# Gated cross-attention layer followed by a top-two mixture-of-experts feed-forward block

A Trainium2 kernel in raw Bass, and a series of changes to it. Each change is traced through the code, then its result is given.

The five engine queues run separate programs that are ordered only by semaphores. `token_loop` pipelines sixteen tiles of 128 tokens through normalisation, attention, a second normalisation, a shared feed-forward part and routing, while `gpsimd` scatters each routed row twice into `rows_dram`. `expert_loop` then walks 39 slot tiles with a four-deep gather ring and the tile's expert row in a register; its middle steps are a runtime `Fori` of three turns. Most matrix products are split into a high and a low part that pass through shared PSUM banks. At the end the expert results are read back as two planes, weighted, added to `x_sb` on `vector` for the first twelve tiles and, for the last four, summed in PSUM on `tensor` and copied to `x_sb` by `scalar`, and stored.

## The inputs

The reference program's inputs, by name, type and shape:

~~~text
x: float32 [2, 1024, 256]
ctx_1024: float32 [2, 64, 256]
g_xattn: float32 [1]
g_ffn: float32 [1]
L0_xattn_Wq: float32 [256, 16, 64]
L0_xattn_bq: float32 [16, 64]
L0_xattn_Wk: float32 [256, 16, 64]
L0_xattn_bk: float32 [16, 64]
L0_xattn_Wv: float32 [256, 16, 64]
L0_xattn_bv: float32 [16, 64]
L0_xattn_Wo: float32 [16, 64, 256]
L0_xattn_bo: float32 [256]
L0_ffn_W_gate_router: float32 [256, 8]
L0_ffn_expert_bias: float32 [8]
L0_ffn_Wg: float32 [8, 256, 192]
L0_ffn_Wu: float32 [8, 256, 192]
L0_ffn_Wd: float32 [8, 192, 256]
L0_ffn_Wg_s: float32 [256, 192]
L0_ffn_Wu_s: float32 [256, 192]
L0_ffn_Wd_s: float32 [192, 256]
~~~

## The kernel

This version passes the check below. Parts that the changes do not touch are left out, as marked.

~~~python
from contextlib import ExitStack
import concourse.bass as bass
from concourse import mybir
F32 = mybir.dt.float32
F32R = mybir.dt.float32r
I32 = mybir.dt.int32
U32 = mybir.dt.uint32
ALU = mybir.AluOpType
ACT = mybir.ActivationFunctionType
AX_X = mybir.AxisListType.X
P = 128
B, SEQ, D = 2, 1024, 256
KV = 64
H, DH = 16, 64
HP = H // 2
HK = H * KV
KC = D // P
E, F = 8, 192
FH = F // 2
FA = P
FB = F - FA
TOKENS = B * SEQ
T = TOKENS // P
TB = SEQ // P
TOPK = 2
SLOT_TILES = (TOKENS * TOPK + E * (P - 1)) // P
Q = SLOT_TILES + 1
RING = 4
TURNS = 2
ROW = D + 4
REGION = T
PAD_TILE = E * REGION
BATCHES = [(0, 3), (3, 6), (6, 9), (9, 12), (12, 14), (14, 15), (15, 16)]
FIRST = 6
NB = 12
PLANE = 4
KEEP = 8
LN_EPS = 1e-5
ROUTE_EPS = 1e-20
FAR = 8192.0
BIG = 3.0e38
def flamingo_layer(nc, x, ctx_kv, g_xattn, g_ffn, Wq, bq, Wk, bk, Wv, bv, Wo, bo,
                   W_router, expert_bias, Wg, Wu, Wd, Wg_s, Wu_s, Wd_s, out):
    stack = ExitStack()
    with stack:
        def sb(name, shape, dt=F32):
            return stack.enter_context(nc.sbuf_tensor(name, shape, dt))
        def sem(name):
            return stack.enter_context(nc.semaphore(name))
        x_sb = sb("x_sb", [P, T, D])
        folded = ExitStack()
        AB_hi, AB_lo = [folded.enter_context(nc.sbuf_tensor(name, [P, B, 2, KC * HK], F32R)) for name in ("AB_hi", "AB_lo")]
# ... lines 53 to 146 left out
        def fb(name, shape, dt=F32):
            return fold.enter_context(nc.sbuf_tensor(name, shape, dt))
# ... lines 149 to 167 left out
        CHUNKS = T // 2
        bank = [stack.enter_context(nc.psum_tensor(f"bank{i}", [P, 512], F32)) for i in range(2, 8)]
        scores_ps = stack.enter_context(nc.psum_tensor("scores_ps", [P, HK], F32))
# ... lines 171 to 186 left out
        rows_dram = nc.dram_tensor("rows_dram", [(PAD_TILE + 1) * P, ROW], F32, kind="Internal").ap()
        routed_dram = nc.dram_tensor("routed_dram", [TOPK * TOKENS, D], F32, kind="Internal").ap()
# ... lines 189 to 209 left out
        pads_put = sem("pads_put")
        filled = [sem(f"filled{s}") for s in range(REGION - FIRST + 1)]
        tile_row_done = sem("tile_row_done")
        tile_src_done = sem("tile_src_done")
        wd_hi_done = sem("wd_hi_done")
        wd_lo_done = sem("wd_lo_done")
        wd_lo_late = sem("wd_lo_late")
        sct_idx_done = sem("sct_idx_done")
        gathered = [sem(f"gathered{k}") for k in range(RING)]
        scattered = [sem(f"scattered{k}") for k in range(RING)]
        gT_done = sem("gT_done")
        gT_hi_done = sem("gT_hi_done")
        gT_lo_done = sem("gT_lo_done")
# ... lines 223 to 229 left out
        ycopy_done = sem("ycopy_done")
        low_turns_done = sem("low_turns_done")
        plane0_loaded = [sem(f"plane0_loaded{c}") for c in range(T // PLANE)]
        plane1_loaded = [sem(f"plane1_loaded{c}") for c in range(T // PLANE)]
        weights_done = sem("weights_done")
        diag_done = sem("diag_done")
        tail_summed = sem("tail_summed")
        tail_copied = sem("tail_copied")
        chunk_turns_done = sem("chunk_turns_done")
        plane0_added = sem("plane0_added")
        plane1_added = sem("plane1_added")
        late_read = sem("late_read")
        const_step = sem("const_step")
        const_half = sem("const_half")
        gates_done = sem("gates_done")
# ... lines 245 to 299 left out
        NG = 2
        GC = HP // NG
        FOLD_JOBS = HP // 2
        B_BANKS = [bank[i] for i in (0, 1, 2, 4, 5)]
        def token_loop(step, between=lambda t: None):
            for t in range(-3, T):
                between(t)
                step(t, t % 2)
        def expert_loop(eng, step):
            turns = (SLOT_TILES - 5 - 2 * RING) // (TURNS * RING)
            for j in range(-4, 2 * RING):
                step(j, j % (TURNS * RING), None)
            with eng.Fori(0, turns) as i:
                for k in range(TURNS * RING):
                    step(TURNS * RING * (i + 1) + k, k, i)
            for j in range(TURNS * RING * (turns + 1), SLOT_TILES + 2):
                step(j, j % (TURNS * RING), None)
        def fold_bank(j):
            return bank[j][:, :] if j < 6 else scores_ps[:, (j - 6) * 512:(j - 5) * 512]
        def fold_ps(j):
            return fold_bank(j).rearrange("q (m b k) -> q b m k", b=B, k=KV)
        def fold_cols(ap, j):
            return ap[:, :, 4 * KV * j:4 * KV * (j + 1)].rearrange("q b (m k) -> q b m k", k=KV)
        def in_tiles(j):
            return not isinstance(j, int) or 0 <= j < SLOT_TILES
        def ring_turn(j, k, i, ahead):
            return (j + ahead) // RING if i is None else TURNS * i + (2 + (k + ahead) // RING)
        def inside(t):
            return 0 <= t < T
        def after(eng, s, n):
            if not isinstance(n, int) or n > 0:
                eng.wait_ge(s, n)
        def store(eng, c):
            b, t = c // (TB // 2), 2 * c % TB
            eng.dma_start(out[b, t * P:(t + 2) * P, :].rearrange("(t p) d -> p t d", p=P),
                          x_sb[:, 2 * c:2 * c + 2, :]).then_inc(out_stored, 16)
        def load_plane(eng, k, t, n, loaded):
            rows = routed_dram[t * TOPK * P:(t + n) * TOPK * P, :].rearrange("(t p k) d -> p t k d", p=P, k=TOPK)
            eng.dma_start(plane[k][:, t:t + n, :], rows[:, :, k, :]).then_inc(loaded, 16)
# ... lines 339 to 345 left out
        def fill_next(eng, s):
            areas = rows_dram[0:PAD_TILE * P, :].rearrange("(e s p) d -> s p e d", s=REGION, p=P)
            eng.dma_start(areas[FIRST - 1 + s], pad_rows[:, :].unsqueeze(1).to_broadcast([P, E, ROW])).then_inc(filled[s], 16)
        block = stack.enter_context(nc.Block())
        @block.sync
        def _(sp):
# ... lines 352 to 362 left out
            sp.dma_start(expert_b[:, :], expert_bias.partition_broadcast(P)).then_inc(ld_misc, 16)
            sp.dma_start(x_sb[:, 0:TB, :], x[0].rearrange("(t p) d -> p t d", p=P)).then_inc(ld_x[0], 16)
            sp.dma_start(Wv_sb[:, :, :], Wv.rearrange("(k p) h f -> p k (h f)", p=P)).then_inc(ld_vo, 16)
            sp.dma_start(Wo_sb[:, :, :], Wo.rearrange("(c p) f d -> (p f) c d", p=2)).then_inc(ld_vo, 16)
            sp.dma_start(raw_sh[:, :, 0:F], Wg_s.rearrange("(k p) f -> p k f", p=P)).then_inc(ld_sh, 16)
            sp.dma_start(raw_sh[:, :, F:2 * F], Wu_s.rearrange("(k p) f -> p k f", p=P)).then_inc(ld_sh, 16)
            sp.dma_start(raw_sh[:, :, 2 * F:], W_router.rearrange("(k p) e -> p k e", p=P)).then_inc(ld_sh, 16)
            sp.dma_start(raw_ds[:, :, :], Wd_s.rearrange("(k p) d -> p k d", p=FH)).then_inc(ld_sh, 16)
            sp.dma_start(x_sb[:, TB:T, :], x[1].rearrange("(t p) d -> p t d", p=P)).then_inc(ld_x[1], 16)
            fill_first(sp)
            sp.wait_ge(B_done, HP)
# ... lines 374 to 383 left out
            for n in range(4):
                if n < 2:
                    sp.wait_ge(w_lo_done, E - 1 + n)
                else:
                    sp.wait_ge(wd_lo_done, n - 1)
                sp.dma_start(raw_d[n % 2][:, :, 0, :], Wd[2 * n:2 * n + 2, 0:FA, :].rearrange("e p d -> p e d")).then_inc(ld_d[n % 2], 16)
                for p in range(2):
                    sp.dma_start(raw_d[n % 2][p * FB:(p + 1) * FB, :, 1, :],
                                 Wd[2 * n:2 * n + 2, FA:F, :].rearrange("e p d -> p e d")).then_inc(ld_d[n % 2], 16)
                fill_next(sp, E - 1 + n)
            src_regs = [sp.alloc_register(f"src{r}") for r in range(RING)]
            sources = []
            turns, late_turns = [], []
            def turn_values(row):
                return [sp.value_load(row[:, r:r + 1], min_val=16 * (TOKENS // P // RING), max_val=16 * (SLOT_TILES // RING + 1))
                        for r in range(RING)]
            sp.wait_ge(tile_src_done, 1)
            for r in range(KEEP):
                sp.wait_ge(rows_put[r], 16 * TOPK * T // KEEP)
            sp.wait_ge(pads_put, 16)
            def expert_step(j, k, i):
                n = j + RING
                if k % RING == 0 and in_tiles(n):
                    sp.load(src_regs, tile_src[0:1, bass.ds(n, RING)])
                    sources[:] = [sp.snap(r, min_val=0, max_val=PAD_TILE * P) for r in src_regs]
                if in_tiles(n):
                    after(sp, sct_idx_done, j + 1)
                    sp.dma_start(xg[k % RING][:, :], rows_dram[bass.ds(sources[k % RING], P), :]).then_inc(gathered[k % RING], 16)
                if isinstance(j, int) and j == 3:
                    sp.wait_ge(low_turns_done, 1)
                    turns[:] = turn_values(low_turns[0:1, :])
                if isinstance(j, int) and 4 <= j < 4 + T // PLANE:
                    sp.wait_ge(chunk_turns_done, 1)
                    late_turns.append(turn_values(chunk_turns[0:1, j - 4, :]))
            expert_loop(sp, expert_step)
            for r in range(RING):
                sp.wait_ge(scattered[r], turns[r])
            for c in range(T // PLANE):
                load_plane(sp, 0, c * PLANE, PLANE, plane0_loaded[c])
            sp.wait_ge(late_added, NB)
            for c in range(T // PLANE):
                for r in range(RING):
                    sp.wait_ge(scattered[r], late_turns[c][r])
                load_plane(sp, 1, c * PLANE, PLANE, plane1_loaded[c])
            for c in range(4, NB // 2):
                sp.wait_ge(plane1_added, 2 * (c + 1))
                store(sp, c)
            for r in range(RING):
                sp.wait_ge(scattered[r], 16 * len(range(r, SLOT_TILES, RING)))
            sp.wait_ge(out_stored, 16 * (T // 2))
        @block.gpsimd
        def _(pool):
# ... lines 436 to 457 left out
            nc.gpsimd.iota(pair_row[:, :], [[TOPK * P, T]], base=0, channel_multiplier=TOPK,
                           allow_small_or_imprecise_dtypes=True).then_inc(const_route, 1)
            nc.gpsimd.memset(pad_rows[:, D + TOPK:D + TOPK + 1], FAR).then_inc(pad_ready, 1)
            nc.gpsimd.iota(before[:, :, :], [[-1, E], [1, E]], base=0, channel_multiplier=0,
                           allow_small_or_imprecise_dtypes=True).then_inc(const_route, 1)
# ... lines 463 to 479 left out
                nc.gpsimd.tensor_scalar(shift1[:, ts], shift1[:, ts], -1.0, 1.0, ALU.mult, ALU.add).then_inc(ln1_step, 1)
                pool.wait_ge(ln1_step, 4 * b + 4)
            norm_factors(0)
            def between(t):
                if t == -1:
                    norm_factors(1)
            def put_rows(t, pair):
                if t == 0:
                    pool.wait_ge(filled[0], 16 * E)
                if t >= FIRST:
                    pool.wait_ge(filled[t - FIRST + 1], 16)
                for k in pair:
                    pool.wait_ge(xn2_done, t + 1)
                    nc.gpsimd.indirect_dma_start(rows_dram[:, :], bass.IndirectOffsetOnAxis(ap=slot_i[:, t, k:k + 1], axis=0),
                                                 xn2[:, t % KEEP, :], None).then_inc(rows_put[t % KEEP], 16)
            def put_tile(t, pair=range(TOPK)):
                b = [t < z for _, z in BATCHES].index(True)
                pool.wait_ge(slot_done, b + 1)
                pool.wait_ge(payload_done, b + 1)
                put_rows(t, pair)
            def second_norm(w):
                pool.wait_ge(mv2_done, w + 1)
                after(pool, xn2_done, w)
                nc.gpsimd.tensor_tensor(ve2[:, :], mv2[:, 1:2], eps_col[:, :], ALU.add).then_inc(ln2_step, 1)
                nc.gpsimd.tensor_tensor(neg_mean2[:, :], mv2[:, 0:1], minus_one[:, :], ALU.mult).then_inc(ln2_step, 1)
                pool.wait_ge(ln2_step, 4 * w + 1)
                nc.gpsimd.tensor_tensor(rstd2[:, :], ve2[:, :], minus_half[:, 0:1], ALU.pow).then_inc(ln2_step, 1)
                pool.wait_ge(ln2_step, 4 * w + 3)
                nc.gpsimd.tensor_tensor(shift2[:, :], neg_mean2[:, :], rstd2[:, :], ALU.mult).then_inc(ln2_step, 1)
            def step(t, q):
                w, m = t - 1, t + 1
                if inside(w):
                    second_norm(w)
                if 6 <= t < T - 2:
                    put_tile(t - 6)
                if t == T - 3:
                    put_tile(8)
                if t == T - 1:
                    put_tile(9, [1])
                    put_tile(10)
                if inside(m):
                    pool.wait_ge(inv_done, m + 1)
                    pr = prob[1 - q][:, :].rearrange("p (h k) -> p h k", k=KV)
                    nc.gpsimd.tensor_tensor(pr, pr, row_inv[:, :].unsqueeze(2).to_broadcast([P, H, KV]),
                                            ALU.mult).then_inc(norm_done, 1)
                if 2 <= t < 2 + E:
                    e = t - 2
                    pool.wait_ge(w_hi_done, e + 1)
                    nc.gpsimd.tensor_tensor(W_lo[:, KC * e:KC * (e + 1), :], raw_w[q],
                                            W_hi[:, KC * e:KC * (e + 1), :].bitcast(F32), ALU.subtract).then_inc(w_lo_done, 1)
                if 2 + E <= t < 4 + E:
                    n = t - 2 - E
                    part = slice(4 * n, 4 * n + 4)
                    pool.wait_ge(wd_hi_done, n + 1)
                    nc.gpsimd.tensor_tensor(Wd_lo[:, part, :], raw_d[n % 2][:, :, :, :].rearrange("p e k d -> p (e k) d"),
                                            Wd_hi[:, part, :].bitcast(F32), ALU.subtract).then_inc(wd_lo_done, 1)
                if t == T - 2:
                    put_tile(9, [0])
            token_loop(step, between)
            second_norm(T - 1)
            put_tile(11)
            for t in range(BATCHES[4][0], T):
                put_tile(t)
            def late_add(z):
                pool.wait_ge(late_read, z + 1)
                nc.gpsimd.tensor_tensor(x_sb[:, z, :], late_out[:, z, :], x_sb[:, z, :], ALU.add).then_inc(late_added, 1)
            def expert_step(j, k, i):
                s = j - 2
# ... lines 548 to 559 left out
        def _(act):
# ... lines 561 to 580 left out
            def between(t):
                if t == -2:
                    act.wait_ge(ld_sh, 64)
                    nc.scalar.activation(Wsh_hi[:, :, :], raw_sh[:, :, :], ACT.Copy).then_inc(wsh_hi_done, 1)
                    nc.scalar.activation(Wds[:, :, :], raw_ds[:, :, :], ACT.Copy, scale=half_tgf[0:FH, 0:1]).then_inc(wsh_hi_done, 1)
                if t == 0:
                    act.wait_ge(const_route, 10)
                    nc.scalar.activation(upper[:, :], upper_f, ACT.Copy).then_inc(upper_done, 1)
                if t == 3:
                    act.wait_ge(ln1_step, 8)
# ... lines 591 to 596 left out
            def second_norm(w):
                act.wait_ge(ln2_step, 4 * w + 4)
                after(act, rows_put[w % KEEP], 16 * TOPK * (w // KEEP))
                nc.scalar.activation(xn2[:, w % KEEP, D + TOPK:D + TOPK + 1], pair_row[:, w:w + 1], ACT.Copy)
                nc.scalar.activation(xn2[:, w % KEEP, 0:D], x_sb[:, w, :], ACT.Identity,
                                     scale=rstd2[:, 0:1], bias=shift2[:, 0:1]).then_inc(xn2_done, 1)
            def high_xn2(w, q):
                act.wait_ge(x2T_done, w + 1)
                after(act, h_done, w - 1)
                nc.scalar.activation(xn2T_hi[q][:, :, :], xT_ps[:, 0:D].rearrange("p (k s) -> p k s", k=KC),
                                     ACT.Copy).then_inc(x2T_hi_done, 1)
            def late_hidden(z):
                act.wait_ge(lhT_ps_done, z + 1)
                after(act, late_done, z - 1)
                nc.scalar.activation(lhT[z % 2][:, :, :], lhT_ps[z][0:FH, 0:2 * P].rearrange("p (k s) -> p k s", k=2),
                                     ACT.Copy).then_inc(lhT_done, 1)
            def step(t, q):
                u, v, m, w, n = t + 2, t - 2, t + 1, t - 1, t + 3
                folding = t == -1
                scores_first = t < 2
                def exponentials():
                    act.wait_ge(sub_done, m + 1)
                    nc.scalar.activation(prob[1 - q][:, :], prob[1 - q][:, :], ACT.Exp).then_inc(exp_done, 1)
                if inside(m) and not scores_first:
                    exponentials()
                if inside(u):
# ... lines 623 to 653 left out
                if 2 + E <= t < 6 + E:
# ... lines 655 to 657 left out
                    act.wait_ge(scores_done, TB)
                    nc.scalar.activation(Wd_hi[:, 4 * n:4 * n + 4, :], raw_d[n % 2][:, :, :, :].rearrange("p e k d -> p (e k) d"), ACT.Copy).then_inc(wd_hi_done, 1)
            token_loop(step, between)
            def late_copy(z):
                act.wait_ge(late_done, z + 1)
                nc.scalar.activation(late_out[:, z, :], late_ps[z][:, 0:D], ACT.Copy).then_inc(late_read, 1)
            gates_of_shared(T - 2)
            second_norm(T - 1)
# ... lines 666 to 675 left out
            def expert_step(j, k, i):
# ... lines 677 to 695 left out
                    nc.scalar.activation(hT_hi[:, :, :], ehT_ps[(k + 1) % 2][:, 0:2 * P].rearrange("p (k s) -> p k s", k=2),
                                         ACT.Copy).then_inc(ehT_hi_done, 1)
                if in_tiles(c):
                    act.wait_ge(ey_done, c + 1)
                    after(act, scattered[kc], 16 * ring_turn(j, k, i, -2))
                    nc.scalar.activation(y_sb[kc][:, :], ey_ps[k % 2][:, 0:D], ACT.Copy).then_inc(ycopy_done, 1)
                n = j - (SLOT_TILES - 2 * (T - NB) + 1) if isinstance(j, int) else -1
                if 0 <= n < 2 * (T - NB):
                    if n == 0:
                        act.wait_ge(weights_done, 1)
                        act.wait_ge(const_step, 5)
                    nc.scalar.activation(diag[n], ident[:, :], ACT.Copy, scale=weight[:, NB + n // 2, n % 2:n % 2 + 1]).then_inc(diag_done, 1)
            expert_loop(act, expert_step)
            late_hidden(NB + 3)
            for c in range(4):
                act.wait_ge(plane1_added, 2 * (c + 1))
                store(act, c)
            for z in range(NB, T):
                act.wait_ge(tail_summed, z - NB + 1)
                nc.scalar.activation(x_sb[:, z, :], late_ps[z][:, 0:D], ACT.Copy).then_inc(tail_copied, 1)
                if z % 2:
                    act.wait_ge(tail_copied, z - NB + 1)
                    store(act, z // 2)
        @block.vector
        def _(dve):
# ... lines 721 to 741 left out
            def norm_stats(b):
                dve.wait_ge(ld_x[b], 16)
                for t in range(b * TB, (b + 1) * TB):
                    nc.vector.bn_stats(stats1[:, t, :], x_sb[:, t, :]).then_inc(stats1_done, 1)
                for t in range(b * TB, (b + 1) * TB):
                    dve.wait_ge(stats1_done, t + 1)
                    nc.vector.bn_aggr(mv1[:, t, :], stats1[:, t, :]).then_inc(mv1_done, 1)
            norm_stats(0)
            for kc in range(KC):
                for j in range(FOLD_JOBS):
                    n = kc * FOLD_JOBS + j
                    dve.wait_ge(A_hi_done, n + 1)
                    nc.vector.tensor_tensor(fold_cols(A_lo[:, :, kc, :], j), fold_ps(n),
                                            fold_cols(A_hi[:, :, kc, :], j).bitcast(F32), ALU.subtract).then_inc(A_done, 1)
            norm_stats(1)
            def finish_v():
# ... lines 758 to 767 left out
            def B_low(pairs):
                for c in pairs:
                    dve.wait_ge(B_hi_done, c + 1)
                    nc.vector.scalar_tensor_tensor(out=B_lo[:, :, c, :],
                                                   in0=B_BANKS[c % 5][:, :].rearrange("p (b d) -> p b d", b=B),
                                                   scalar=tgate[:, 0:1], in1=B_hi[:, :, c, :].bitcast(F32),
                                                   op0=ALU.mult, op1=ALU.subtract).then_inc(B_done, 1)
            def shared_low():
                dve.wait_ge(wsh_hi_done, 1)
                nc.vector.tensor_tensor(Wsh_lo[:, :, :], raw_sh[:, :, :], Wsh_hi[:, :, :].bitcast(F32),
                                        ALU.subtract).then_inc(wsh_done, 1)
            dve.wait_ge(gates_done, 2)
            dve.wait_ge(const_step, 5)
            steps = [0]
            def chain(ins):
                steps[0] += 1
                ins.then_inc(route_step, 1)
                dve.wait_ge(route_step, steps[0])
            def choose(b):
                a, z = BATCHES[b]
                g = z - a
                part = score_at[:, 0:g * E].rearrange("p (t e) -> p t e", e=E)
                first = e_at[:, 0:g * TOPK].rearrange("p (t k) -> p t k", k=TOPK)
                dve.wait_ge(logit_done, z)
                chain(nc.vector.tensor_scalar(part, exp_neg[:, a:z, :], 1.0, None, ALU.add))
                chain(nc.vector.reciprocal(part, part))
                chain(nc.vector.tensor_tensor(choice[:, 0:g, :], part,
                                              expert_b[:, :].unsqueeze(1).to_broadcast([P, g, E]), ALU.add))
                for t in range(g):
                    largest = nc.vector.max(top[:, t, :], choice[:, t, :])
                chain(largest)
                for t in range(g):
                    index = nc.vector.max_index(top_e[:, t, :], top[:, t, :], choice[:, t, :])
                chain(index)
                nc.vector.tensor_tensor(first[:, :, 0], top_e[:, 0:g, 0], top_e[:, 0:g, 1], ALU.min)
                chain(nc.vector.tensor_tensor(first[:, :, 1], top_e[:, 0:g, 0], top_e[:, 0:g, 1], ALU.max))
                chain(nc.vector.tensor_tensor(hot[:, a:z, :, :], iota_e[:, :].unsqueeze(1).unsqueeze(1).to_broadcast([P, g, TOPK, E]),
                                              first.unsqueeze(3).to_broadcast([P, g, TOPK, E]), ALU.is_equal))
                r = a % KEEP
                n = min(g, KEEP - r)
                after(dve, rows_put[(z - 1) % KEEP], 16 * TOPK * ((z - 1) // KEEP))
                put = nc.vector.tensor_copy(xn2[:, r:r + n, D:D + TOPK], first[:, 0:n, :])
                if n < g:
                    put = nc.vector.tensor_copy(xn2[:, 0:g - n, D:D + TOPK], first[:, n:g, :])
                put.then_inc(payload_done, 1)
                with nc.allow_low_precision(reason="sums of zeros and ones"):
                    nc.vector.tensor_reduce(mask[:, a:z, :], hot[:, a:z, :, :].rearrange("p t k e -> p t e k"),
                                            AX_X, ALU.add).then_inc(mask_done, 1)
            def place(b, last=False):
                a, z = BATCHES[b]
                g = z - a
                rank = rank_at[:, 0:g * E].rearrange("p (t e) -> p t e", e=E)
                dve.wait_ge(rank_ps_done, b + 1)
                chain(nc.vector.tensor_tensor(hot_val[:, a:z, :, :], hot[:, a:z, :, :],
                                              rank.unsqueeze(2).to_broadcast([P, g, TOPK, E]), ALU.mult))
                with nc.allow_low_precision(reason="row numbers, whole and under 2 ** 15"):
                    nc.vector.tensor_reduce(slot_i[:, a:z, :], hot_val[:, a:z, :, :], AX_X, ALU.add).then_inc(slot_done, 1)
                if last:
                    return
                dve.wait_ge(mask_done, b + 1)
                chain(nc.vector.tensor_reduce(part_ps, mask[:, a:z, :].bitcast(F32).rearrange("p t e -> p e t"), AX_X, ALU.add))
                nc.vector.tensor_tensor(carry[:, :], part_ps, carry[:, :].bitcast(F32), ALU.add).then_inc(carry_done, 1)
                dve.wait_ge(carry_done, b + 2)
            def tables():
# ... lines 832 to 855 left out
                nc.vector.tensor_scalar(low_turns[:, :], low_turns[:, :], RING.bit_length() - 1, 4, ALU.logical_shift_right,
                                        ALU.logical_shift_left).then_inc(low_turns_done, 1)
            def hidden(v):
                dve.wait_ge(tanh_done, v + 1)
                nc.vector.scalar_tensor_tensor(out=gate_act[:, :], in0=tanh_g[:, :], scalar=1.0, in1=h_ps[:, 0:F],
                                               op0=ALU.add, op1=ALU.mult).then_inc(gact_done, 1)
                dve.wait_ge(gact_done, v + 1)
                nc.vector.tensor_tensor(late_hid[:, v, :], gate_act[:, :], h_ps[:, F:2 * F], ALU.mult).then_inc(hid_done, 1)
            def stacked_low(low, high, ps):
                nc.vector.tensor_tensor(low, ps[:, 0:P], high[:, 0, :].bitcast(F32), ALU.subtract)
                return nc.vector.tensor_tensor(high[FB:P, 1, :], ps[FB:P, P:2 * P], high[FB:P, 1, :].bitcast(F32), ALU.subtract)
            def low_xn2(w, q):
                dve.wait_ge(x2T_hi_done, w + 1)
                nc.vector.tensor_tensor(xn2T_lo[q][:, :, :], xT_ps[:, 0:D].rearrange("p (k s) -> p k s", k=KC),
                                        xn2T_hi[q][:, :, :].bitcast(F32), ALU.subtract).then_inc(x2T_lo_done, 1)
            def second_norm(t):
                dve.wait_ge(att_done, t + 1)
                dve.wait_ge(xn_done, t + 1)
                nc.vector.tensor_tensor(x_sb[:, t, :], att_ps[:, 0:D], x_sb[:, t, :], ALU.add).then_inc(x2_done, 1)
                dve.wait_ge(x2_done, t + 1)
                after(dve, mv2_done, t)
                nc.vector.bn_stats(stats2[:, :], x_sb[:, t, :]).then_inc(stats2_done, 1)
                dve.wait_ge(stats2_done, t + 1)
                after(dve, ln2_step, 4 * t)
                nc.vector.bn_aggr(mv2[:, :], stats2[:, :]).then_inc(mv2_done, 1)
            def step(t, q):
                u, v, m, w = t + 2, t - 2, t + 1, t - 1
                sc = scores_ps[:, :].rearrange("p (h k) -> p h k", k=KV)
                if inside(u):
                    dve.wait_ge(xT_hi_done, u + 1)
                    nc.vector.tensor_tensor(xnT_lo[q][:, :, :], xT_ps[:, 0:D].rearrange("p (k s) -> p k s", k=KC),
                                            xnT_hi[q][:, :, :].bitcast(F32), ALU.subtract).then_inc(xT_lo_done, 1)
                if t == -2:
                    finish_v()
# ... lines 890 to 893 left out
                if inside(t):
                    for h in range(2):
                        dve.wait_ge(pT_hi_done, 2 * t + h + 1)
                        nc.vector.tensor_tensor(pT_lo[:, 4 * h:4 * h + 4, :], pT_ps[h][:, :].rearrange("p (c s) -> p c s", c=4),
                                                pT_hi[:, 4 * h:4 * h + 4, :].bitcast(F32), ALU.subtract).then_inc(pT_lo_done, 1)
                if inside(m):
                    dve.wait_ge(exp_done, m + 1)
# ... lines 901 to 906 left out
                if t == -1:
                    B_low(range(HP // 2, HP))
                if inside(v):
                    hidden(v)
                if inside(u):
                    dve.wait_ge(scores_done, u + 1)
                    after(dve, sub_done, u)
                    nc.vector.tensor_reduce(row_max[:, :], sc, AX_X, ALU.max).then_inc(max_done, 1)
                if inside(w) and t < T - 2:
                    low_xn2(w, 1 - q)
                if inside(u):
                    dve.wait_ge(max_done, u + 1)
                    after(dve, pT_done, 2 * t + 2)
                    nc.vector.tensor_tensor(prob[q][:, :].rearrange("p (h k) -> p h k", k=KV), sc,
                                            row_max[:, :].unsqueeze(2).to_broadcast([P, H, KV]),
                                            ALU.subtract).then_inc(sub_done, 1)
                for b, (_, z) in enumerate(BATCHES):
                    if z + 2 == t:
                        place(b)
                    if z + 1 == t:
                        choose(b)
                if inside(t):
                    second_norm(t)
                if t >= T - 2:
                    low_xn2(w, 1 - q)
            dve.wait_ge(const_route, 10)
            dve.wait_ge(ld_misc, 64)
            chain(nc.vector.tensor_scalar(before[:, :, :], before[:, :, :], 0.0, None, ALU.is_lt))
            nc.vector.tensor_copy(carry[:, :], base_tiles[:, :]).then_inc(carry_done, 1)
            dve.wait_ge(carry_done, 1)
            token_loop(step)
            place(4)
            choose(5)
            low_xn2(T - 1, (T - 1) % 2)
            hidden(T - 2)
            place(5)
            choose(6)
            dve.wait_ge(count_ps_done, 1)
            place(6, last=True)
            tables()
            hidden(T - 1)
            for n in (2, 3):
                part = slice(4 * n, 4 * n + 4)
                dve.wait_ge(wd_hi_done, n + 1)
                nc.vector.tensor_tensor(Wd_lo[:, part, :], raw_d[n % 2][:, :, :, :].rearrange("p e k d -> p (e k) d"),
                                        Wd_hi[:, part, :].bitcast(F32), ALU.subtract).then_inc(wd_lo_late, 1)
            def scores_again():
                chain(nc.vector.tensor_scalar(score[:, :, :], exp_neg[:, :, :], 1.0, None, ALU.add))
                chain(nc.vector.reciprocal(score[:, :, :], score[:, :, :]))
            def pick():
                chain(nc.vector.tensor_tensor(hot_val[:, :, :, :], hot[:, :, :, :],
                                              score[:, :, :].unsqueeze(2).to_broadcast([P, T, TOPK, E]), ALU.mult))
                chain(nc.vector.tensor_reduce(picked[:, :, :], hot_val[:, :, :, :], AX_X, ALU.add))
            def weigh():
                chain(nc.vector.tensor_tensor(den[:, :], picked[:, :, 0], picked[:, :, 1], ALU.add))
                chain(nc.vector.tensor_scalar(den[:, :], den[:, :], ROUTE_EPS, None, ALU.add))
                chain(nc.vector.reciprocal(den[:, :], den[:, :]))
                chain(nc.vector.tensor_scalar(den[:, :], den[:, :], tgate[:, 1:2], None, ALU.mult))
                nc.vector.tensor_tensor(weight[:, :, :], picked[:, :, :], den[:, :].unsqueeze(2).to_broadcast([P, T, TOPK]),
                                        ALU.mult).then_inc(weights_done, 1)
            def count_chunks():
                chain(nc.vector.tensor_scalar(chunk_count[:, :], chunk_slots[:, :], float(P - 1), None, ALU.add))
                chain(nc.vector.tensor_scalar(chunk_count[:, :], chunk_count[:, :], P.bit_length() - 1, None, ALU.logical_shift_right))
                chain(nc.vector.tensor_scalar(chunk_slots[:, :], chunk_count[:, :], start_f[0:1, E - 1:E], None, ALU.add))
                chain(nc.vector.tensor_tensor(chunk_turns[:, :, :], chunk_slots[:, :].unsqueeze(2).to_broadcast([1, T // PLANE, RING]),
                                              ring_ahead[:, :].unsqueeze(1).to_broadcast([1, T // PLANE, RING]), ALU.add))
                nc.vector.tensor_scalar(chunk_turns[:, :, :], chunk_turns[:, :, :], RING.bit_length() - 1, 4, ALU.logical_shift_right,
                                        ALU.logical_shift_left).then_inc(chunk_turns_done, 1)
            def expert_step(j, k, i):
                n, d = j + 1, j - 1
                kn, kx = (k + 1) % RING, (k + 1) % 2
                ki = (k + 1) % (2 * RING)
                if isinstance(j, int) and j == 4:
                    scores_again()
                if isinstance(j, int) and j == 5:
                    pick()
                if isinstance(j, int) and j == 6:
                    weigh()
                if isinstance(j, int) and j == 3:
                    count_chunks()
                if in_tiles(n):
                    dve.wait_ge(gT_hi_done, n + 1)
                    nc.vector.tensor_tensor(xnT_lo[kx][:, :, :], gT_ps[kx][:, 0:D].rearrange("p (k s) -> p k s", k=KC),
                                            xnT_hi[kx][:, :, :].bitcast(F32), ALU.subtract).then_inc(gT_lo_done, 1)
                if in_tiles(j):
                    dve.wait_ge(esilu_done, j + 1)
# ... lines 993 to 1004 left out
            def add_low(c):
                dve.wait_ge(plane0_loaded[c], 16)
                for t in range(c * PLANE, (c + 1) * PLANE):
                    nc.vector.scalar_tensor_tensor(out=x_sb[:, t, :], in0=plane[0][:, t, :], scalar=weight[:, t, 0:1],
                                                   in1=x_sb[:, t, :], op0=ALU.mult, op1=ALU.add).then_inc(plane0_added, 1)
            dve.wait_ge(late_added, NB)
            dve.wait_ge(weights_done, 1)
            for c in range(NB // PLANE):
                add_low(c)
                dve.wait_ge(plane1_loaded[c], 16)
                for t in range(c * PLANE, (c + 1) * PLANE):
                    dve.wait_ge(plane0_added, t + 1)
                    nc.vector.scalar_tensor_tensor(out=x_sb[:, t, :], in0=plane[1][:, t, :], scalar=weight[:, t, 1:2],
                                                   in1=x_sb[:, t, :], op0=ALU.mult, op1=ALU.add).then_inc(plane1_added, 1)
        @block.tensor
        def _(pe):
# ... lines 1021 to 1070 left out
            def between(t):
                if t == 0:
                    pe.wait_ge(B_done, HP)
                if t == 2:
                    pe.wait_ge(wsh_done, 1)
                    pe.wait_ge(wsh_hi_done, 2)
                if t == 2:
                    pe.wait_ge(upper_done, 1)
# ... lines 1079 to 1088 left out
            def shared_up(v, q):
                pe.wait_ge(x2T_lo_done, v + 1)
                after(pe, hid_done, v)
                after(pe, logit_done, v)
                for k in range(KC):
                    mm = split_product(h_ps[:, 0:2 * F + E], xn2T_hi[q][:, k, :], xn2T_lo[q][:, k, :],
                                       Wsh_hi[:, k, :], Wsh_lo[:, k, :], k == 0, k == KC - 1)
                mm.then_inc(h_done, 1)
# ... lines 1097 to 1102 left out
            def late_down(z):
                pe.wait_ge(lhT_done, z + 1)
                after(pe, late_read, min(z, NB) - 2)
                for k in range(2):
                    mm = nc.tensor.matmul(late_ps[z][:, 0:D], lhT[z % 2][:, k, :], Wds[:, k, :], start=(k == 0), stop=(k == 1 and z < NB))
                mm.then_inc(late_done, 1)
            def tail_sum(z, weights, rows, last=False):
                mm = nc.tensor.matmul(late_ps[z][:, 0:D], weights, rows, start=False, stop=last)
# ... lines 1111 to 1117 left out
            def rank(b):
                a, z = BATCHES[b]
                g = z - a
                pe.wait_ge(mask_done, b + 1)
                pe.wait_ge(carry_done, b + 1)
                nc.tensor.matmul(rank_at[:, 0:g * E], upper[:, :], mask[:, a:z, :].rearrange("p t e -> p (t e)"),
                                 start=True, stop=False, skip_group_check=True)
                for n in range(1, g):
                    nc.tensor.matmul(rank_at[:, n * E:g * E], ones_r[:, :], mask[:, a:z - n, :].rearrange("p t e -> p (t e)"),
                                     start=False, stop=False, skip_group_check=True)
                nc.tensor.matmul(rank_at[:, 0:g * E], ones_r[:, :], carry[:, :].unsqueeze(1).to_broadcast([P, g, E]),
                                 start=False, stop=True, skip_group_check=True).then_inc(rank_ps_done, 1)
            def transpose_xn2(w):
                pe.wait_ge(xn2_done, w + 1)
                pe.wait_ge(xT_lo_done, min(w + 4, T))
                for k in range(KC):
                    mm = nc.tensor.transpose(xT_ps[:, k * P:(k + 1) * P], xn2[:, w % KEEP, k * P:(k + 1) * P], ident[:, :])
                mm.then_inc(x2T_done, 1)
# ... lines 1136 to 1145 left out
            def step(t, q):
# ... lines 1147 to 1166 left out
                if inside(u):
# ... lines 1168 to 1170 left out
                    for half in range(2):
                        cols = slice(half * 512, half * 512 + 512)
                        acc = scores_ps[:, cols]
                        for k in range(KC):
                            mm = split_product(acc, xnT_hi[q][:, k, :], xnT_lo[q][:, k, :],
                                               A_hi[:, b, k, cols], A_lo[:, b, k, cols], k == 0, k == KC - 1)
                    mm.then_inc(scores_done, 1)
                for b, (_, z) in enumerate(BATCHES):
                    if z + 2 == t:
                        rank(b)
                if inside(w) and t < T - 2:
                    transpose_xn2(w)
                if inside(t):
                    attention(t)
                if t >= T - 2:
                    transpose_xn2(w)
            token_loop(step, between)
            rank(4)
            shared_up(T - 2, T % 2)
            pe.wait_ge(pT_lo_done, 2 * T)
            late_transpose(0)
            late_transpose(1)
# ... lines 1193 to 1204 left out
            for z in range(4, NB):
                late_transpose(z)
                late_down(z - 1)
            late_down(NB - 1)
            pe.wait_ge(tile_row_done, 1)
            pe.wait_ge(w_lo_done, E)
            pe.wait_ge(wd_lo_done, 2)
            pe.wait_ge(wd_lo_late, 2)
            pe.wait_ge(late_read, NB)
            row_regs = [[pe.alloc_register(f"row{q}_{r}") for r in range(RING)] for q in range(TURNS)]
            def expert_step(j, k, i):
                n, y, d = j + 1, j - 2, j - 1
                kn, kr = (k + 1) % RING, k % RING
                if in_tiles(y):
                    y_row = pe.snap(row_regs[(k - 2) // RING % TURNS][(k - 2) % RING], min_val=0, max_val=KC * (E - 1))
                if in_tiles(j):
                    h_row = pe.snap(row_regs[k // RING % TURNS][kr], min_val=0, max_val=KC * (E - 1))
                if in_tiles(n):
                    after(pe, gathered[kn], 16 * (ring_turn(j, k, i, 1) + 1))
# ... lines 1224 to 1251 left out
                if in_tiles(y):
                    pe.wait_ge(ehT_lo_done, y + 1)
                    after(pe, ycopy_done, y - 1)
                    stacked_product(ey_ps[k % 2][:, 0:D], hT_hi, hT_lo,
                                    [Wd_hi[:, bass.ds(y_row + c, 1), :] for c in range(2)],
                                    [Wd_lo[:, bass.ds(y_row + c, 1), :] for c in range(2)]).then_inc(ey_done, 1)
            expert_loop(pe, expert_step)
            late_transpose(NB + 3)
# ... lines 1260 to 1264 left out
            for z in range(NB, T):
                pe.wait_ge(plane0_loaded[z // PLANE], 16)
                tail_sum(z, diag[2 * (z - NB)], plane[0][:, z, :])
            for z in range(NB, T):
                pe.wait_ge(plane1_loaded[z // PLANE], 16)
                tail_sum(z, diag[2 * (z - NB) + 1], plane[1][:, z, :], last=True)
_INS = ['x', 'ctx_1024', 'g_xattn', 'g_ffn', 'L0_xattn_Wq', 'L0_xattn_bq', 'L0_xattn_Wk', 'L0_xattn_bk',
        'L0_xattn_Wv', 'L0_xattn_bv', 'L0_xattn_Wo', 'L0_xattn_bo', 'L0_ffn_W_gate_router', 'L0_ffn_expert_bias',
        'L0_ffn_Wg', 'L0_ffn_Wu', 'L0_ffn_Wd', 'L0_ffn_Wg_s', 'L0_ffn_Wu_s', 'L0_ffn_Wd_s']
def kernel(**inputs):
# ... lines 1275 to 1280 left out
    for name in _INS:
        a = _np.ascontiguousarray(inputs[name])
        arrays[f"in_{name}_dram"] = a
        args.append(nc.dram_tensor(f"in_{name}_dram", a.shape, _mybir.dt.from_np(a.dtype), kind="ExternalInput").ap())
    args.append(nc.dram_tensor("out_dram", (B, SEQ, D), F32, kind="ExternalOutput").ap())
# ... lines 1286 to 1289 left out
~~~

## The check

Each version is built for the chip and then run in the instruction-level simulator with its race detector on. The run must end, and the outputs must be finite and agree with the reference within bounds. A version can fail by a data race (a PSUM bank conflict among them), a semaphore race, a deadlock, NaN or inf, wrong values, a read of memory that it has not written, or a refusal by the build. The simulator fills memory that was never written with NaN and refuses most reads of bytes that still belong to an earlier tile.

## Change 1, to the kernel above

~~~diff
--- before.py
+++ after.py
@@ -393,10 +393,6 @@
                 fill_next(sp, E - 1 + n)
             src_regs = [sp.alloc_register(f"src{r}") for r in range(RING)]
             sources = []
-            turns, late_turns = [], []
-            def turn_values(row):
-                return [sp.value_load(row[:, r:r + 1], min_val=16 * (TOKENS // P // RING), max_val=16 * (SLOT_TILES // RING + 1))
-                        for r in range(RING)]
             sp.wait_ge(tile_src_done, 1)
             for r in range(KEEP):
                 sp.wait_ge(rows_put[r], 16 * TOPK * T // KEEP)
@@ -409,13 +405,13 @@
                 if in_tiles(n):
                     after(sp, sct_idx_done, j + 1)
                     sp.dma_start(xg[k % RING][:, :], rows_dram[bass.ds(sources[k % RING], P), :]).then_inc(gathered[k % RING], 16)
-                if isinstance(j, int) and j == 3:
-                    sp.wait_ge(low_turns_done, 1)
-                    turns[:] = turn_values(low_turns[0:1, :])
-                if isinstance(j, int) and 4 <= j < 4 + T // PLANE:
-                    sp.wait_ge(chunk_turns_done, 1)
-                    late_turns.append(turn_values(chunk_turns[0:1, j - 4, :]))
             expert_loop(sp, expert_step)
+            sp.wait_ge(chunk_turns_done, 1)
+            late_turns = [[sp.value_load(chunk_turns[0:1, c, r:r + 1], min_val=16 * (TOKENS // P // RING), max_val=16 * (SLOT_TILES // RING + 1))
+                           for r in range(RING)] for c in range(T // PLANE)]
+            sp.wait_ge(low_turns_done, 1)
+            turns = [sp.value_load(low_turns[0:1, r:r + 1], min_val=16 * (TOKENS // P // RING), max_val=16 * (SLOT_TILES // RING + 1))
+                     for r in range(RING)]
             for r in range(RING):
                 sp.wait_ge(scattered[r], turns[r])
             for c in range(T // PLANE):
@@ -425,7 +421,7 @@
                 for r in range(RING):
                     sp.wait_ge(scattered[r], late_turns[c][r])
                 load_plane(sp, 1, c * PLANE, PLANE, plane1_loaded[c])
-            for c in range(4, NB // 2):
+            for c in range(NB // 2):
                 sp.wait_ge(plane1_added, 2 * (c + 1))
                 store(sp, c)
             for r in range(RING):
@@ -707,9 +703,6 @@
                     nc.scalar.activation(diag[n], ident[:, :], ACT.Copy, scale=weight[:, NB + n // 2, n % 2:n % 2 + 1]).then_inc(diag_done, 1)
             expert_loop(act, expert_step)
             late_hidden(NB + 3)
-            for c in range(4):
-                act.wait_ge(plane1_added, 2 * (c + 1))
-                store(act, c)
             for z in range(NB, T):
                 act.wait_ge(tail_summed, z - NB + 1)
                 nc.scalar.activation(x_sb[:, z, :], late_ps[z][:, 0:D], ACT.Copy).then_inc(tail_copied, 1)
@@ -982,7 +975,7 @@
                     pick()
                 if isinstance(j, int) and j == 6:
                     weigh()
-                if isinstance(j, int) and j == 3:
+                if isinstance(j, int) and j == 7:
                     count_chunks()
                 if in_tiles(n):
                     dve.wait_ge(gT_hi_done, n + 1)
@@ -1011,6 +1004,7 @@
             dve.wait_ge(weights_done, 1)
             for c in range(NB // PLANE):
                 add_low(c)
+            for c in range(NB // PLANE):
                 dve.wait_ge(plane1_loaded[c], 16)
                 for t in range(c * PLANE, (c + 1) * PLANE):
                     dve.wait_ge(plane0_added, t + 1)
~~~

The change loads the turn counts after `expert_loop`, moves `count_chunks` to `j == 7`, issues four more output stores from `sync`, and adds every `plane[0]` chunk before any `plane[1]` chunk. Two things are to be checked: whether `chunk_turns` and `low_turns` hold their final counts when `sync` loads them, and whether each `store` follows both additions to its part of `x_sb`.

`count_chunks` is called at `j == 7`, and the first loop of `expert_loop` runs `range(-4, 2 * RING)`, so 7 is its last int `j` and the call is traced once. Its last write of `chunk_turns` carries `.then_inc(chunk_turns_done, 1)`, and `tables` puts `low_turns_done` on its final shift of `low_turns`. `sync` waits for each semaphore directly before the matching `value_load` calls. Both waits follow its gathers, so `vector` can reach step 7 first. The loaded counts are final.

`plane1_added` rises once per `t`, from 0 to 11, and each of those additions waits for `plane0_added` to reach `t + 1`. The Trainium skill's PSUM page calls VectorE's queue strict FIFO, so a count of `2 * (c + 1)` covers tiles `2c` and `2c + 1`, exactly what `store(sp, c)` reads. The loop over `add_low` waits only for `plane0_loaded`, whose loads `sync` issues before any `plane[1]` load. Six stores from `sync` and two from `scalar` bring `out_stored` to 96 + 32 = 128, the awaited `16 * (T // 2)`.

Verdict: it passes the check.

Result: the version passed the check.

## Change 2, on top of change 1

~~~diff
--- before.py
+++ after.py
@@ -213,7 +213,6 @@
         tile_src_done = sem("tile_src_done")
         wd_hi_done = sem("wd_hi_done")
         wd_lo_done = sem("wd_lo_done")
-        wd_lo_late = sem("wd_lo_late")
         sct_idx_done = sem("sct_idx_done")
         gathered = [sem(f"gathered{k}") for k in range(RING)]
         scattered = [sem(f"scattered{k}") for k in range(RING)]
@@ -479,20 +478,20 @@
             def between(t):
                 if t == -1:
                     norm_factors(1)
-            def put_rows(t, pair):
+            def put_rows(t):
                 if t == 0:
                     pool.wait_ge(filled[0], 16 * E)
                 if t >= FIRST:
                     pool.wait_ge(filled[t - FIRST + 1], 16)
-                for k in pair:
+                for k in range(TOPK):
                     pool.wait_ge(xn2_done, t + 1)
                     nc.gpsimd.indirect_dma_start(rows_dram[:, :], bass.IndirectOffsetOnAxis(ap=slot_i[:, t, k:k + 1], axis=0),
                                                  xn2[:, t % KEEP, :], None).then_inc(rows_put[t % KEEP], 16)
-            def put_tile(t, pair=range(TOPK)):
+            def put_tile(t):
                 b = [t < z for _, z in BATCHES].index(True)
                 pool.wait_ge(slot_done, b + 1)
                 pool.wait_ge(payload_done, b + 1)
-                put_rows(t, pair)
+                put_rows(t)
             def second_norm(w):
                 pool.wait_ge(mv2_done, w + 1)
                 after(pool, xn2_done, w)
@@ -506,13 +505,11 @@
                 w, m = t - 1, t + 1
                 if inside(w):
                     second_norm(w)
-                if 6 <= t < T - 2:
+                if 6 <= t < T - 1:
                     put_tile(t - 6)
-                if t == T - 3:
-                    put_tile(8)
                 if t == T - 1:
-                    put_tile(9, [1])
                     put_tile(10)
+                    put_tile(11)
                 if inside(m):
                     pool.wait_ge(inv_done, m + 1)
                     pr = prob[1 - q][:, :].rearrange("p (h k) -> p h k", k=KV)
@@ -523,17 +520,16 @@
                     pool.wait_ge(w_hi_done, e + 1)
                     nc.gpsimd.tensor_tensor(W_lo[:, KC * e:KC * (e + 1), :], raw_w[q],
                                             W_hi[:, KC * e:KC * (e + 1), :].bitcast(F32), ALU.subtract).then_inc(w_lo_done, 1)
-                if 2 + E <= t < 4 + E:
+                if 2 + E <= t < 6 + E:
                     n = t - 2 - E
                     part = slice(4 * n, 4 * n + 4)
                     pool.wait_ge(wd_hi_done, n + 1)
                     nc.gpsimd.tensor_tensor(Wd_lo[:, part, :], raw_d[n % 2][:, :, :, :].rearrange("p e k d -> p (e k) d"),
                                             Wd_hi[:, part, :].bitcast(F32), ALU.subtract).then_inc(wd_lo_done, 1)
                 if t == T - 2:
-                    put_tile(9, [0])
+                    put_tile(9)
             token_loop(step, between)
             second_norm(T - 1)
-            put_tile(11)
             for t in range(BATCHES[4][0], T):
                 put_tile(t)
             def late_add(z):
@@ -905,7 +901,7 @@
                     dve.wait_ge(scores_done, u + 1)
                     after(dve, sub_done, u)
                     nc.vector.tensor_reduce(row_max[:, :], sc, AX_X, ALU.max).then_inc(max_done, 1)
-                if inside(w) and t < T - 2:
+                if inside(w):
                     low_xn2(w, 1 - q)
                 if inside(u):
                     dve.wait_ge(max_done, u + 1)
@@ -920,8 +916,6 @@
                         choose(b)
                 if inside(t):
                     second_norm(t)
-                if t >= T - 2:
-                    low_xn2(w, 1 - q)
             dve.wait_ge(const_route, 10)
             dve.wait_ge(ld_misc, 64)
             chain(nc.vector.tensor_scalar(before[:, :, :], before[:, :, :], 0.0, None, ALU.is_lt))
@@ -930,19 +924,14 @@
             token_loop(step)
             place(4)
             choose(5)
+            hidden(T - 2)
             low_xn2(T - 1, (T - 1) % 2)
-            hidden(T - 2)
             place(5)
             choose(6)
             dve.wait_ge(count_ps_done, 1)
             place(6, last=True)
             tables()
             hidden(T - 1)
-            for n in (2, 3):
-                part = slice(4 * n, 4 * n + 4)
-                dve.wait_ge(wd_hi_done, n + 1)
-                nc.vector.tensor_tensor(Wd_lo[:, part, :], raw_d[n % 2][:, :, :, :].rearrange("p e k d -> p (e k) d"),
-                                        Wd_hi[:, part, :].bitcast(F32), ALU.subtract).then_inc(wd_lo_late, 1)
             def scores_again():
                 chain(nc.vector.tensor_scalar(score[:, :, :], exp_neg[:, :, :], 1.0, None, ALU.add))
                 chain(nc.vector.reciprocal(score[:, :, :], score[:, :, :]))
@@ -1172,12 +1161,10 @@
                 for b, (_, z) in enumerate(BATCHES):
                     if z + 2 == t:
                         rank(b)
-                if inside(w) and t < T - 2:
+                if inside(w):
                     transpose_xn2(w)
                 if inside(t):
                     attention(t)
-                if t >= T - 2:
-                    transpose_xn2(w)
             token_loop(step, between)
             rank(4)
             shared_up(T - 2, T % 2)
@@ -1202,8 +1189,7 @@
             late_down(NB - 1)
             pe.wait_ge(tile_row_done, 1)
             pe.wait_ge(w_lo_done, E)
-            pe.wait_ge(wd_lo_done, 2)
-            pe.wait_ge(wd_lo_late, 2)
+            pe.wait_ge(wd_lo_done, 4)
             pe.wait_ge(late_read, NB)
             row_regs = [[pe.alloc_register(f"row{q}_{r}") for r in range(RING)] for q in range(TURNS)]
             def expert_step(j, k, i):
~~~

The change moves all `Wd_lo` subtractions to `gpsimd`, drops `wd_lo_late`, puts each tile whole, and reorders `transpose_xn2`, `low_xn2` and `hidden` around the last tokens. Two things are to be checked: whether the `wd_hi_done` and `wd_lo_done` waits around the `raw_d` refills can all be met, and whether `xT_ps` is overwritten only after `low_xn2` has read its previous contents.

`gpsimd` raises `w_lo_done` to 8 over steps 2 to 9, which meets the waits of `sync` for 7 and 8. `scalar` raises `wd_hi_done` at steps 10 to 13, and `gpsimd` now subtracts at the same four. Each subtraction waits for `wd_hi_done` at `n + 1`, so its `wd_lo_done` means that both readers of `raw_d[n % 2]` have finished. The refills for `n` 2 and 3 wait for 1 and 2, given at steps 10 and 11, and are used at 12 and 13. The fourth subtraction gives `tensor` its 4.

`transpose_xn2(w)` waits for `xn2_done` at `w + 1`. That count stands behind `ln2_step`, `mv2_done` and so `second_norm(w)` on `vector`. In step `w`, `low_xn2(w - 1)` precedes `second_norm(w)`; the Trainium skill's PSUM page calls that queue strict FIFO, so the old `xT_ps` has been read. The wait on `xT_lo_done`, 16 here, covers the earlier readers. `hidden(T - 2)` needs `shared_up(T - 2)`, hence `low_xn2(14)` of step 15, and nothing from `low_xn2(T - 1)`.

Verdict: it passes the check.

Result: the version passed the check.

## Change 3, to the kernel above

~~~diff
--- before.py
+++ after.py
@@ -868,6 +868,10 @@
                 dve.wait_ge(x2T_hi_done, w + 1)
                 nc.vector.tensor_tensor(xn2T_lo[q][:, :, :], xT_ps[:, 0:D].rearrange("p (k s) -> p k s", k=KC),
                                         xn2T_hi[q][:, :, :].bitcast(F32), ALU.subtract).then_inc(x2T_lo_done, 1)
+            def late_add(z):
+                dve.wait_ge(late_done, z + 1)
+                dve.wait_ge(plane0_added, z + 1)
+                nc.vector.tensor_tensor(x_sb[:, z, :], late_ps[z % 3][:, 0:D], x_sb[:, z, :], ALU.add).then_inc(late_read, 1)
             def second_norm(t):
                 dve.wait_ge(att_done, t + 1)
                 dve.wait_ge(xn_done, t + 1)
@@ -912,7 +916,7 @@
                     dve.wait_ge(scores_done, u + 1)
                     after(dve, sub_done, u)
                     nc.vector.tensor_reduce(row_max[:, :], sc, AX_X, ALU.max).then_inc(max_done, 1)
-                if inside(w) and t < T - 2:
+                if inside(w):
                     low_xn2(w, 1 - q)
                 if inside(u):
                     dve.wait_ge(max_done, u + 1)
@@ -927,8 +931,6 @@
                         choose(b)
                 if inside(t):
                     second_norm(t)
-                if t >= T - 2:
-                    low_xn2(w, 1 - q)
             dve.wait_ge(const_route, 10)
             dve.wait_ge(ld_misc, 64)
             chain(nc.vector.tensor_scalar(before[:, :, :], before[:, :, :], 0.0, None, ALU.is_lt))
@@ -937,8 +939,8 @@
             token_loop(step)
             place(4)
             choose(5)
+            hidden(T - 2)
             low_xn2(T - 1, (T - 1) % 2)
-            hidden(T - 2)
             place(5)
             choose(6)
             dve.wait_ge(count_ps_done, 1)
~~~

The change defines a `late_add` in the `vector` block, moves `low_xn2` ahead of `second_norm` in the last two steps, and puts `hidden(T - 2)` before `low_xn2(T - 1)`. Two things are to be checked: whether `late_read` receives exactly the increments its waiters count, and whether `x2T_hi_done` can reach each moved wait while `pe` runs `transpose_xn2` after `attention`.

`late_read` is raised by `late_copy(z)` on `scalar`, once per `z`. `late_add(z)` on `gpsimd` waits for `z + 1`, `late_down(z)` for `min(z, NB) - 2`, and `tensor` for `NB` before its experts. The `late_add` added to the `vector` block carries another increment, but the diff adds no call, and unchanged lines of that block cannot call a name it did not have. The counts stay as they were.

In steps 14 and 15 `low_xn2(w)` waits for `x2T_hi_done` at 14 and 15. `tensor` transposes that tile after `attention(t)`, whose `pT_lo` halves `vector` writes earlier in the same step, above `low_xn2`. The transpose's `xn2_done` goes back to `second_norm(w)`, which `vector` ran one step before. None of this needs `second_norm(t)`, so both waits are met.

After the loop `hidden(T - 2)` waits for `tanh_done` 15. `scalar` calls `gates_of_shared(T - 2)` ahead of `second_norm(T - 1)`, and `shared_up(T - 2)` waits for `x2T_lo_done` 15, from `low_xn2(14)`. `low_xn2(T - 1)` can follow.

Verdict: it passes the check.

Result: the version passed the check.
